# A change to a kernel

A Trainium2 kernel in raw Bass. Each change is traced through the code before it is run; then its result is given, and at the end why.

## The inputs

From the reference program:

~~~python
kernel_name = 'mk_vit_tower_d1_tok_img256_r4_304ad4'
~~~

The reference program's inputs, by name, type and shape:

~~~text
x: float32 [4, 64, 64, 64]
L0_tok_conv1_w: float32 [16, 64]
L0_tok_conv1_b: float32 [16]
L0_tok_bn_gamma: float32 [16]
L0_tok_bn_beta: float32 [16]
L0_tok_bn_mean: float32 [16]
L0_tok_bn_var: float32 [16]
L0_tok_conv2_w: float32 [9, 16]
L0_tok_conv2_b: float32 [9]
L0_attn_Wq: float32 [64, 64]
L0_attn_bq: float32 [64]
L0_attn_Wk: float32 [64, 64]
L0_attn_bk: float32 [64]
L0_attn_Wv: float32 [64, 64]
L0_attn_bv: float32 [64]
L0_ffn_router_w: float32 [32, 64]
L0_ffn_router_b: float32 [32]
L0_ffn_W1: float32 [32, 64, 16]
L0_ffn_b1: float32 [32, 16]
L0_ffn_W2: float32 [32, 16, 64]
L0_ffn_b2: float32 [32, 64]
~~~

## The kernel

This version passes the check below. Parts that the changes do not touch are left out, as marked.

~~~python
import numpy as np
import concourse.bass as bass
from concourse import mybir
from contextlib import ExitStack
F32 = mybir.dt.float32
BF16 = mybir.dt.bfloat16
I32 = mybir.dt.int32
ALU = mybir.AluOpType
ACT = mybir.ActivationFunctionType
AX_X = mybir.AxisListType.X
ds = bass.ds
B, C, IMG, W = 4, 64, 64, 64
O, TAPS = 16, 9
D = W
HH = 2
TILES = IMG // HH
S = TILES * 128
QB = 1024
BT = QB // 128
NQ = S // QB
BLOCKS = B * NQ
PAIRS = TILES // 2
E, H = 32, 16
FT = E * H // 128
RING = 4
GRING = NQ + 1
HRING = NQ + 2
SCALE = float(D) ** -0.5
# ... lines 29 to 34 left out
GUARD_STEPS = 4
# ... lines 36 to 39 left out
def columns(parts):
    at, out = 0, {}
    for name, n in parts.items():
        out[name] = (at, at + n)
        at += n
# ... lines 45 to 60 stand in the diff
HALF = PAIRS // 2
def attention(n, g):
# ... lines 63 to 81 stand in the diff
        12: at(5, "cc"),
        13: at(5, "cv"),
# ... lines 84 to 124 left out
        self.of, self.nth, self.earlier, self.before_block = {}, {}, {}, []
        held, count = {}, [0] * PLACES
# ... lines 127 to 138 left out
def vit_block_kernel(nc, x, once, kept, out):
    filters = nc.dram_tensor("filters", (BLOCKS, HH, TAPS, BT * W), F32).ap()
    choices = nc.dram_tensor("choices", (BLOCKS, E, 2, 512), BF16).ap()
    plan = whole_plan()
    places = Places(plan)
    with ExitStack() as ctx:
        def sb(name, shape, dt=F32):
            return ctx.enter_context(nc.sbuf_tensor(name, shape, dt))
        def sem(name):
            return ctx.enter_context(nc.semaphore(name))
        xin = sb("xin", [128, 2, TILES + 2, W])
        hres = sb("hres", [128, HRING * BT, D])
        tap_product = sb("tap_product", [128, 2, BT, W])
        conv1 = sb("conv1", [128, 2, 512])
        conv1_first = sb("conv1_first", [128, 512])
        table_loaded = sb("table_loaded", [1, 1])
        filters_sb = sb("filters_sb", [128, 2, 512])
        filter_ring = sb("filter_ring", [128, SLOTS, CHUNK, BT * W])
# ... lines 157 to 159 left out
        probs = sb("probs", [128, RING, QB])
# ... lines 161 to 169 left out
        chosen = sb("chosen", [128, FT, 2, 512], BF16)
# ... lines 171 to 174 left out
        ones = sb("ones", [128, 128])
        ident_bf = sb("ident_bf", [128, 128], BF16)
# ... lines 177 to 185 stand in the diff
        w = sb("w", [128, KEPT_N])
        conv1_w = sb("conv1_w", [128, 64])
        conv2_w = sb("conv2_w", [128, 64])
        w1 = sb("w1", [128, E * H])
        mask_w = sb("mask_w", [128, E * H], BF16)
        router_w = sb("router_w", [128, E])
        b2_parts = sb("b2_parts", [128, 2, D], BF16)
# ... lines 193 to 195 left out
        wqk = sb("wqk", [64, 2, 128])
# ... lines 197 to 204 stand in the diff
        w2 = keep["w2"].rearrange("p (f d) -> p f d", f=FT)
# ... lines 206 to 239 stand in the diff
        diag_ready, shifted_ready, shifted_copied = sem("diag_ready"), sem("shifted_ready"), sem("shifted_copied")
# ... lines 241 to 253 stand in the diff
            return g_copied[i % GRING], 32 * ((i - NQ) // GRING + 1)
        def image_rows(b, half, lo, hi):
# ... lines 256 to 261 stand in the diff
        def _(sp):
            def load_image(b, lo, hi, loaded, halves=range(HH)):
                for half in halves:
                    sp.dma_start(*image_rows(b, half, lo, hi)).then_inc(loaded, 16)
            def store_block(m):
                fin = f"fin@{m}"
                sp.wait_ge(drained[places.of[fin]], places.nth[fin])
                for half in range(HH):
                    rows = out.rearrange("b (c h q t) w -> b q h c (t w)", c=C, h=HH, q=NQ)
                    sp.dma_start(rows[m // NQ, m % NQ, half, :, :],
# ... lines 272 to 283 stand in the diff
                for c in range(2):
                    sp.dma_start(choices[i, :, c, :], onehot_t[64 * c:64 * c + E, :]).then_inc(choices_stored, 16)
                sp.wait_ge(choices_stored, 32 * (i - CHOSEN_BY_DMA[0] + 1))
                for f in range(FT):
                    rows = choices[i, f * 128 // H:(f + 1) * 128 // H, :, :].rearrange("e c n -> e (c n)")
                    sp.dma_start(chosen[:, f, :, :].rearrange("p c n -> p (c n)"),
# ... lines 290 to 303 stand in the diff
                g = f"g@{i}"
                sp.wait_ge(drained[places.of[g]], places.nth[g])
                for c in range(2):
                    part = g_t[:, i % GRING, :, half_of(c)]
                    sp.dma_start(part[rows_of(1 - c)], part[rows_of(c)]).then_inc(g_copied[i % GRING], 16)
# ... lines 309 to 327 stand in the diff
            spread_filters(NQ + 1)
# ... lines 329 to 353 left out
        def _(pool):
# ... lines 355 to 360 left out
            pool.drain()
            P.engine_nop().then_inc(constants_ready, 1)
# ... lines 363 to 377 stand in the diff
            pool.drain()
            P.tensor_scalar(centred_qk[:, :, D], wqk[:, :, 0], 1.0 / BIAS_AT, None,
                            ALU.mult).then_inc(qk_weights_ready, 1)
            part = g_tile[0:64, :, 0:32]
# ... lines 382 to 388 left out
            pool.drain()
            P.tensor_scalar(centred_qk[:, :, 0], row_mean[:, :], -1.0 / D, None, ALU.mult)
            P.tensor_scalar(row_mean[:, :], row_mean[:, :], 1.0 / D, None, ALU.mult)
# ... lines 392 to 398 stand in the diff
            pool.drain()
            P.tensor_tensor(b2_rest[:, 0, :], keep["b2"][0:E, :], b2_bf[:, 0, :], ALU.subtract)
            pool.drain()
# ... lines 402 to 407 left out
            for r in range(2):
# ... lines 409 to 411 left out
                pool.drain()
                P.tensor_copy(b2_parts[64 * r:64 * r + E, 1, :], b2_bf[:, 2, :])
                pool.drain()
# ... lines 415 to 425 stand in the diff
                P.tensor_copy(mask_w[64 * r:64 * r + E, :], load["mask"][0:E])
                pool.drain()
            P.engine_nop().then_inc(pool_weights_ready, 1)
        @block.tensor
        def _(pe):
            T = nc.tensor
            def wait_free(fill):
                if places.earlier[fill]:
                    wait_drained(places.earlier[fill])
            def wait_drained(fill):
                pe.wait_ge(drained[places.of[fill]], places.nth[fill])
# ... lines 437 to 443 stand in the diff
                    pe.wait_ge(power_read, k)
# ... lines 445 to 453 left out
            def turn(tiles, ident=ident):
                for j in range(BT // 2):
                    for h in range(2):
                        for a in range(2):
                            last = T.matmul(both[rows_of(a), h, j * 64:(j + 1) * 64], tiles[2 * j + a][rows_of(h)],
                                            ident[rows_of(h), rows_of(h)], start=True, stop=True)
                return last
            def fill(full):
# ... lines 462 to 471 stand in the diff
                k = places.of[full]
                mine, done = place[k], filled[k]
                par, q = i // NQ % 2, i % NQ
# ... lines 475 to 487 stand in the diff
                        pe.wait_ge(conv_weights_ready, 1)
                    for b in sorted({k // NQ for k in blocks_with(i)}):
                        pe.wait_ge(x_loaded[b % 2], 32 * (b // 2 + 1))
                    for k in blocks_with(i):
                        for r in range(2):
                            c = r ^ (k - i)
                            last = T.matmul(both[rows_of(c), r, :], conv1_w[rows_of(r), :],
                                            xin[rows_of(r), k // NQ % 2, k % NQ * BT + 1:(k % NQ + 1) * BT + 1, :],
                                            start=True, stop=True)
# ... lines 497 to 502 stand in the diff
                            last = T.matmul(both[rows_of(b), r, :], conv2_w[rows_of(r), :], conv1[rows_of(r), b, :],
# ... lines 504 to 511 stand in the diff
                    else:
                        pe.wait_ge(xn_ready, i + 1)
                        src = keys[:, par, q * BT:(q + 1) * BT, :]
                    last = turn([src[:, t, :] for t in range(BT)])
# ... lines 516 to 522 stand in the diff
                            cols = slice(0, 512) if i < NQ else half_of(c)
                            last = T.matmul(both[rows_of(c), r, 0:cols.stop - cols.start],
# ... lines 525 to 589 left out
            def score(n, g, c):
                i, k = attention(n, g)
                for r in range(2):
                    for h in range(2):
                        last = T.matmul(scores[rows_of(h), c, r * 512:(r + 1) * 512],
                                        keys_t[rows_of(r), i // NQ % 2, k * 128 + 64 * h:k * 128 + 64 * h + 64],
                                        g_t[rows_of(r), i % GRING, c, :], start=True, stop=True)
                return last
            def into_z(n, g):
                i, k = attention(n, g)
                for r in range(2):
                    for h in range(2):
                        for c in range(2):
                            last = T.matmul(z_ps[rows_of(c), h, :], keys[rows_of(h), i // NQ % 2, 2 * k + r, :],
                                            probs[rows_of(h), (2 * g + c) % RING, r * 512:(r + 1) * 512],
                                            start=(begins(n, g) and r == 0), stop=(ends(n, g) and r == 1))
                return last
            def usual_score(n, g):
                for c in range(2):
                    unit = (n * PAIRS + g) * 2 + c
                    if unit > 1:
                        pe.wait_ge(probs_ready, unit - 1)
                    score(n, g, c).then_inc(scores_ready, 1)
            def usual_weigh(n, g):
                if begins(n, g) and (n or g):
                    if n < 2:
                        pe.wait_ge(z_kept, 2 * n + g // HALF)
                    else:
# ... lines 618 to 639 stand in the diff
                        pe.wait_ge(g_tile_ready, (r + 16 * b) * 2 + (u + 1))
# ... lines 641 to 656 left out
                                 start=False, stop=True).then_inc(shifted_ready, 1)
# ... lines 658 to 664 stand in the diff
                for q in range(NQ):
# ... lines 666 to 668 left out
            def shift_if_needed(b):
# ... lines 670 to 692 stand in the diff
                    if n < 2 and i == 0 and k % (PAIRS // NQ) == 0:
                        wait_drained(f"xt@{k // (PAIRS // NQ)}")
                    if k == 0:
                        wait_drained(f"g@{i}")
# ... lines 697 to 703 stand in the diff
                at_once = n < 2 and g == HALF
                if at_once:
                    usual_weigh(n, g - 1)
                for full in names:
# ... lines 708 to 736 stand in the diff
                    A.copy(z_part[:, 2 * n + g // HALF - 1, :, :], z_ps[:, :, :]).then_inc(z_kept, 1)
            def drain(full):
                name, i = split(full)
                if name.startswith("pow"):
# ... lines 741 to 743 left out
                    if k > GUARD_STEPS + 1:
                        A.copy(norm[:, :], z_ps[:, 0, k % 2 * DB:k % 2 * DB + 1]).then_inc(power_read, 1)
                        return
# ... lines 747 to 755 stand in the diff
                    A.copy(o2_sb[:, :], place[k][:, 0, :]).then_inc(lower_copied, 1)
# ... lines 757 to 761 left out
                mine, done = place[k], drained[k]
                turned = both[:, :, 0:BT // 2 * 64].rearrange("p h (j n) -> p h j n", n=64)
# ... lines 764 to 776 stand in the diff
                elif name == "xt":
                    A.copy(in_order(keys_t[:, i // NQ % 2, i % NQ * 512:(i % NQ + 1) * 512]), turned).then_inc(done, 1)
# ... lines 779 to 794 left out
            def exponentiate(n, g):
                for c in range(2):
                    unit = (n * PAIRS + g) * 2 + c
                    act.wait_ge(scores_ready, unit + 1)
# ... lines 799 to 813 stand in the diff
                        if t or u:
# ... lines 815 to 830 left out
                act.drain()
            def shift_if_needed(b):
# ... lines 833 to 879 stand in the diff
            MINE = ("tap", "pz", "o2", "fin")
            def settle():
                dve.drain()
            def wide(v, n):
                return v.unsqueeze(v.ndim).broadcast_to([*v.shape, n])
            def rsqrt(dst, v, half):
# ... lines 886 to 898 left out
                settle()
# ... lines 900 to 909 stand in the diff
                V.reduce_sum(total, squares[:, :, :], AX_X)
                settle()
                V.tensor_scalar(var, total, 1.0 / D, EPS, ALU.mult, ALU.add)
                settle()
# ... lines 914 to 925 stand in the diff
                best = stat[:, 5, :]
# ... lines 927 to 934 left out
                settle()
# ... lines 936 to 954 stand in the diff
                    V.tensor_tensor(z_part[:, 0, :, :], z_part[:, 0, :, :], z_part[:, 2, :, :], ALU.add)
# ... lines 956 to 969 left out
            def drain(full):
# ... lines 971 to 976 left out
                if name.startswith("sum"):
                    part = int(name[3:])
                    slot, before = slot_of(i, part)
                    settle()
                    if part == 0:
# ... lines 982 to 995 stand in the diff
                    dve.wait_ge(choices_loaded, 16 * FT * (i - CHOSEN_BY_DMA[0] + 1))
                    dve.wait_ge(filled[k], places.nth[full])
# ... lines 998 to 1008 left out
                mine, done = place[k], drained[k]
                if full == "tap0@0":
                    dve.wait_ge(x_first_loaded, 32)
# ... lines 1012 to 1020 stand in the diff
                    rows = h2[:, i % 2, :, :].rearrange("p (j a) w -> p a j w", a=2)
                    V.reciprocal(rs, sums[:, :, :, D])
                    settle()
                    for a in range(2):
# ... lines 1025 to 1030 stand in the diff
                    write_normalised(y_block).then_inc(y_ready, 1)
# ... lines 1032 to 1067 left out
            def shift_if_needed(b):
                dve.wait_ge(flag_ready, 1)
                if b == 0:
                    dve.wait_ge(pool_weights_ready, 1)
                with dve.If(dve.value_load(flag[0:1, 0:1], min_val=0, max_val=1)):
                    find_max(b)
                with dve.Else():
                    dve.sem_inc(max_scores_read, 4 * TILES)
                    dve.sem_inc(diag_ready, S // 512)
# ... lines 1077 to 1100 left out
        lo, hi = at[name]
# ... lines 1102 to 1127 left out
    w2c = np.zeros((4, HH, O, TAPS, HH, C), np.float32)
# ... lines 1129 to 1137 left out
    once = _pack(dict(w2c=w2c.reshape(128, -1), w1m=twice(w1m, 0), w1b=twice(w1s, 0),
                      mask=mask.reshape(E, E * H), rm=twice(rm, 0), rb=twice(rs, 0),
                      wvm=value_diag(vm, 1.0), wvb=value_diag(vs, 0.0),
                      wqm=twice(qm.T, 1), wqb=twice(qs.T, 1), wkm=twice(km.T, 1), wkb=twice(ks.T, 1)),
                 ONCE_AT, ONCE_N)
    w2 = a["L0_ffn_W2"].reshape(FT, 128, D).transpose(1, 0, 2)
    kept = _pack(dict(ident=np.eye(128, dtype=np.float32), w1c=w1c.reshape(128, 128), w2=w2,
                      b2=a["L0_ffn_b2"], desc=np.tile(np.arange(E, 0, -1, dtype=np.float32), (128, 1)),
                      bn=np.tile(bn, (8, 1)), b2c=np.tile(a["L0_tok_conv2_b"][order], (128, 1)), e0=e0),
                 KEPT_AT, KEPT_N)
# ... lines 1148 to 1154 left out
~~~

## The check

Each version is built for the chip and then run in the instruction-level simulator with its race detector on. The run must end, and the outputs must be finite and agree with the reference within bounds. A version can fail by a data race, a semaphore race, a deadlock, NaN or inf, wrong values, a read of memory that it has not written, or a refusal by the build. The simulator fills memory that was never written with NaN and refuses most reads of bytes that still belong to an earlier tile.

## Change 1, to the kernel above

~~~diff
--- before.py
+++ after.py
@@ -45,16 +45,17 @@
     return out, at
 ONCE_AT, ONCE_N = columns(ONCE)
 KEPT_AT, KEPT_N = columns(KEPT)
-NONE = ("sum", "ln", "pow", "aw", "z")
+NONE = ("sum", "ln", "pow", "z", "add", "ask", "keep")
 CHOSEN_BY_DMA = range(3, BLOCKS - 2)
-USUAL, FIRST_TAP, TAP_PLACES = 0, 1, 6
+USUAL, FIRST_TAP, TAP_PLACES = 0, 1, 4
 AT_THE_END = {f"{name}@{BLOCKS - 2}": k for name, k in (("hid0", 7), ("hid1", 8), ("hid2", 7), ("hid3", 8), ("o2", 9))}
 AT_THE_END |= {f"{name}@{BLOCKS - 1}": k for name, k in (("hid1", 7), ("hid2", 8), ("o2", 9))}
 PLACES = 10
-WARM_UP = 8
+WARM_UP, KEEP_WARM = 8, 14
 CHUNK = 3
 CHUNKS = TAPS // CHUNK
 SLOTS = 2
+SPARE = SLOTS
 PAIRED = range(1, BLOCKS, 2)
 def at(i, names):
     return [f"{n}@{i}" for n in names.split()] if 0 <= i < BLOCKS else []
@@ -63,19 +64,19 @@
     if n > 1:
         return n, g
     return g // HALF, n * HALF + g % HALF
-ASKED = PAIRS // NQ - 1
 def begins(n, g):
     return g == 0 or n < 2 and g == HALF
 def ends(n, g):
     return g == PAIRS - 1 or n < 2 and g == HALF - 1
 def opening_groups():
-    first = "tap0 tap1 tap2 tap3 tap4 tap5"
     return {
-        -1: [*at(0, "c1 " + first), *at(1, "cc cv"), *at(0, "tap6 tap7 tap8 pow0 aw pow1 pow2"), *at(3, "cc"),
-             *at(0, "pow3 pow4 pow5 pow6"), *at(3, "cv"), *at(0, "xt g")],
+        -1: [*at(0, "c1 tap0 tap1 tap2 tap3"), *at(1, "cc"), *at(0, "tap4 add0 tap5 add1 pow0 tap6 add2"), *at(1, "cv"),
+             *at(0, "tap7 add3 pow1 tap8 add4 pow2 aw add5 pow3 add6 pow4 add7 pow5 add8 pow6 ask keep xt g")],
         0: at(1, "sum0 sum1 sum2 ln"),
         3: at(1, "xt"),
         4: [*at(1, "g"), *at(2, "sum0 sum1 sum2 ln")],
+        5: at(3, "cc"),
+        6: at(3, "cv"),
         HALF: at(3, "sum0 sum1 sum2 ln"),
         10: at(2, "xt"),
         11: at(2, "g"),
@@ -177,9 +178,8 @@
         centred_qk = sb("centred_qk", [64, 2, DB])
         row_mean = sb("row_mean", [64, 2])
         power = sb("power", [DB, 2, DB])
-        first_scale = sb("first_scale", [128, 1])
         flag = sb("flag", [128, 1], I32)
-        norm, judged = sb("norm", [128, 1]), sb("judged", [128, 1])
+        norm = sb("norm", [128, 1])
         g_tile = sb("g_tile", [128, 2, 128])
         max4 = sb("max4", [128, 2, 4])
         neg_max = sb("neg_max", [128, TILES])
@@ -197,8 +197,13 @@
         a_w = sb("a_w", [128, 128])
         bn = sb("bn", [128, 8])
         centred, squares = tap_product[:, 0], tap_product[:, 1]
+        spare_slot = chosen[:, :, :, :].rearrange("p f c n -> p (f c n)").bitcast(F32)[:, 0:CHUNK * BT * W].rearrange(
+            "p (t n) -> p t n", t=CHUNK)
+        first_products = [probs[:, t // 2, t % 2 * 512:t % 2 * 512 + 512].rearrange("p (r w) -> p r w", w=W)
+                          for t in range(TAPS - 1)] + [squares]
         diag = hidden[:, 0, :, :].rearrange("p u (j n) -> p u j n", j=4)
         staged = hidden[:, :, :, :].rearrange("p f c n -> p (f c n)")[:, 0:ONCE_N]
+        tap_weights = staged[:, 0:3 * 128].rearrange("p (k c) -> p k c", k=3)
         load = {n: staged[:, a:z] for n, (a, z) in ONCE_AT.items()}
         keep = {n: w[:, a:z] for n, (a, z) in KEPT_AT.items()}
         ident = keep["ident"]
@@ -206,34 +211,35 @@
         scores = ctx.enter_context(nc.psum_tensor("scores", [128, 2, QB], F32))
         z_ps = ctx.enter_context(nc.psum_tensor("z_ps", [128, 2, 512], F32))
         both = ctx.enter_context(nc.psum_tensor("both", [128, 2, 512], F32))
+        first_h = z_ps[:, 1, :].rearrange("p (r w) -> p r w", w=W)
         score_banks = [scores[:, c, :].rearrange("p (u n) -> p u n", u=2) for c in range(2)]
         place = [both, *(score_banks[c][:, u, :] for c in range(2) for u in range(2)), z_ps[:, 0, :], z_ps[:, 1, :],
                  *score_banks, z_ps]
-        kept_loaded, once_loaded, once_rest_loaded = sem("kept_loaded"), sem("once_loaded"), sem("once_rest_loaded")
+        kept_loaded, once_rest_loaded = sem("kept_loaded"), sem("once_rest_loaded")
+        tap_weights_loaded, conv2_w_loaded, ident_loaded = sem("tap_weights_loaded"), sem("conv2_w_loaded"), sem("ident_loaded")
+        h_ready, h_read, h_kept = sem("h_ready"), sem("h_read"), sem("h_kept")
         kept_first_loaded, qk_loaded = sem("kept_first_loaded"), sem("qk_loaded")
         x_first_loaded = sem("x_first_loaded")
         x_loaded = [sem("x_loaded0"), sem("x_loaded1")]
-        qk_weights_ready, a_written, a_ready = sem("qk_weights_ready"), sem("a_written"), sem("a_ready")
+        qk_weights_ready = sem("qk_weights_ready")
         bn_ready, conv_weights_ready = sem("bn_ready"), sem("conv_weights_ready")
         ones_ready = sem("ones_ready")
         constants_ready, pool_weights_ready = sem("constants_ready"), sem("pool_weights_ready")
         filled = [sem(f"filled{k}") for k in range(PLACES)]
         drained = [sem(f"drained{k}") for k in range(PLACES)]
         scores_ready, probs_ready, pv_done = sem("scores_ready"), sem("probs_ready"), sem("pv_done")
-        scores_ready_again, probs_ready_again = sem("scores_ready_again"), sem("probs_ready_again")
-        pv_done_again = sem("pv_done_again")
         z_copied = sem("z_copied")
         z_kept = sem("z_kept")
-        filters_stored = sem("filters_stored")
-        filters_loaded = [sem(f"filters_loaded{k}") for k in range(SLOTS)]
-        filters_used = [sem(f"filters_used{k}") for k in range(SLOTS)]
+        first_filters_stored, filters_stored = sem("first_filters_stored"), sem("filters_stored")
+        filters_loaded = [sem(f"filters_loaded{k}") for k in range(SLOTS + 1)]
+        filters_used = [sem(f"filters_used{k}") for k in range(SLOTS + 1)]
         xn_ready, upper_hidden = sem("xn_ready"), sem("upper_hidden")
         lower_copied = sem("lower_copied")
         choices_stored, choices_loaded = sem("choices_stored"), sem("choices_loaded")
         y_ready, onehot_ready = sem("y_ready"), sem("onehot_ready")
         out_stored = [sem("out_stored0"), sem("out_stored1")]
         centred_ready, power_written, power_read = sem("centred_ready"), sem("power_written"), sem("power_read")
-        flag_ready, first_scale_ready = sem("flag_ready"), sem("first_scale_ready")
+        flag_ready = sem("flag_ready")
         g_tile_ready = sem("g_tile_ready")
         g_copied = [sem(f"g_copied{k}") for k in range(GRING)]
         max_scores_ready, max_scores_read = sem("max_scores_ready"), sem("max_scores_read")
@@ -241,13 +247,25 @@
         block = ctx.enter_context(nc.Block())
         def groups_of(n):
             return [(g, plan[n].get(g, [])) for g in range(-1, PAIRS + 1)]
+        def load_tap_weights(engine, quarter):
+            rows = slice(32 * quarter, 32 * quarter + 32)
+            mine = len(range(quarter, TAPS, 4))
+            taps = once[rows, 0:3 * 4 * 128].rearrange("p (k i c) -> p k i c", k=3, i=4)[:, 0:mine, quarter, :]
+            engine.dma_start(tap_weights[rows, 0:mine, :], taps).then_inc(tap_weights_loaded, 16)
+        asked = plan[0][-1].index("ask@0")
+        def behind_ask():
+            return [(g, names[asked + 1:] if g < 0 else names) for g, names in groups_of(0)]
         def blocks_with(i):
             return [k for k in (i, i + 1) if k < BLOCKS]
         def filters_stored_with(i):
-            return 16 * HH * min(i + i % 2, BLOCKS - 1)
+            return 16 * HH * (min(i + i % 2, BLOCKS - 1) - 1)
         def slot_of(i, part):
             nth = (i - 1) * CHUNKS + part
-            return nth % SLOTS, nth // SLOTS
+            if nth <= SPARE:
+                return nth, 0
+            return (nth - 1) % SLOTS, (nth - 1) // SLOTS
+        def slot_rows(slot):
+            return spare_slot if slot == SPARE else filter_ring[:, slot, :, :]
         def half_of(c):
             return slice(256 * c, 256 * c + 256)
         def g_copies(i):
@@ -256,6 +274,14 @@
             r0, r1 = max(lo, 1 - half), min(hi, TILES + 2 - half)
             i0 = half * TILES + r0 - 1
             return xin[half * C:(half + 1) * C, b % 2, r0:r1, :], x[b, :, i0:i0 + r1 - r0, :]
+        def tap_shift(t):
+            return divmod([4, 0, 1, 2, 3, 5, 6, 7, 8][t], 3)
+        def tap_columns(t):
+            dw = tap_shift(t)[1]
+            return max(0, 1 - dw), min(W, W + 1 - dw)
+        def residual(i):
+            slot = i % HRING
+            return hres[:, slot * BT:(slot + 1) * BT, :]
         def rows_of(r):
             return slice(64 * r, 64 * r + 64)
         @block.sync
@@ -272,12 +298,14 @@
                                  out_sb[half * C:(half + 1) * C, m % 2, :, :].rearrange("c t w -> c (t w)")
                                  ).then_inc(out_stored[m % 2], 16)
             def store_filters(i):
+                for k in blocks_with(i):
+                    store_filters_of(i, k)
+            def store_filters_of(i, k):
                 cv = f"cv@{i}"
                 sp.wait_ge(drained[places.of[cv]], places.nth[cv])
-                for k in blocks_with(i):
-                    for half in range(HH):
-                        sp.dma_start(filters[k, half, :, :], filters_sb[half * 64:half * 64 + TAPS, half ^ (k - i), :]
-                                     ).then_inc(filters_stored, 16)
+                for half in range(HH):
+                    sp.dma_start(filters[k, half, :, :], filters_sb[half * 64:half * 64 + TAPS, half ^ (k - i), :]
+                                 ).then_inc(first_filters_stored if k == 1 else filters_stored, 16)
             def spread_choices(i):
                 ot = f"ot@{i}"
                 sp.wait_ge(drained[places.of[ot]], places.nth[ot])
@@ -290,14 +318,17 @@
                                  rows.unsqueeze(1).broadcast_to([128 // H, H, 2 * 512])
                                  ).then_inc(choices_loaded, 16)
             def spread_filters(i, parts=range(CHUNKS)):
-                sp.wait_ge(filters_stored, filters_stored_with(i))
+                if i == 1:
+                    sp.wait_ge(first_filters_stored, 16 * HH)
+                else:
+                    sp.wait_ge(filters_stored, filters_stored_with(i))
                 for part in parts:
                     slot, before = slot_of(i, part)
                     if before:
                         sp.wait_ge(filters_used[slot], before)
                     for half in range(HH):
                         rows = filters[i, half, part * CHUNK:(part + 1) * CHUNK, :]
-                        sp.dma_start(filter_ring[half * C:(half + 1) * C, slot, :, :],
+                        sp.dma_start(slot_rows(slot)[half * C:(half + 1) * C],
                                      rows.unsqueeze(0).broadcast_to([C, CHUNK, BT * W])
                                      ).then_inc(filters_loaded[slot], 16)
             def copy_queries(i):
@@ -309,19 +340,24 @@
             def load_next_image(n):
                 sp.wait_ge(xn_ready, NQ * (n // NQ + 1))
                 load_image(n // NQ + 2, 0, TILES + 2, x_loaded[n // NQ % 2])
-            first, taps, rest_of_it = KEPT_AT["b2c"][1], ONCE_AT["w2c"][1], ONCE_AT["wkb"][1]
+            first, ident_end = KEPT_AT["b2c"][1], KEPT_AT["ident"][1]
+            taps, rest_of_it = ONCE_AT["w2c"][1], ONCE_AT["wkb"][1]
             sp.dma_start(w[:, 0:first], kept[:, 0:first]).then_inc(kept_first_loaded, 16)
             load_image(0, 0, BT + 2, x_first_loaded, [0])
-            sp.dma_start(staged[:, 0:taps], once[:, 0:taps]).then_inc(once_loaded, 16)
+            load_tap_weights(sp, 0)
+            load_tap_weights(sp, 2)
             sp.dma_start(staged[0:D, taps:rest_of_it], once[0:D, taps:rest_of_it]).then_inc(qk_loaded, 16)
+            sp.dma_start(w[:, first:ident_end], kept[:, first:ident_end]).then_inc(ident_loaded, 16)
             load_image(0, BT + 2, TILES + 2, x_loaded[0])
-            sp.dma_start(w[:, first:], kept[:, first:]).then_inc(kept_loaded, 16)
+            sp.dma_start(w[:, ident_end:], kept[:, ident_end:]).then_inc(kept_loaded, 16)
+            store_filters_of(1, 1)
+            spread_filters(1)
+            store_filters_of(1, 2)
             load_image(1, 0, TILES + 2, x_loaded[1])
             sp.dma_start(staged[:, rest_of_it:], once[:, rest_of_it:]).then_inc(once_rest_loaded, 16)
-            store_filters(1)
+            spread_filters(2)
             store_filters(3)
-            for i in range(1, NQ):
-                spread_filters(i)
+            spread_filters(3)
             spread_filters(NQ)
             load_next_image(1)
             store_filters(NQ + 1)
@@ -363,15 +399,8 @@
             pool.wait_ge(kept_first_loaded, 16)
             for r in range(2):
                 P.tensor_copy(conv1_w[rows_of(r), 0:O], keep["w1c"][rows_of(r), r * O:(r + 1) * O])
-            pool.wait_ge(once_loaded, 16)
-            for r in range(2):
-                P.tensor_copy(conv2_w[64 * r:64 * r + O, 0:TAPS],
-                              load["w2c"][64 * r:64 * r + O].rearrange("p (t c) -> p t c", c=128)[:, :, 0])
             pool.drain()
             P.engine_nop().then_inc(conv_weights_ready, 1)
-            P.memset(mask_w[:, :], 0.0)
-            P.memset(b2_parts[:, :, :], 0.0)
-            pool.drain()
             pool.wait_ge(qk_loaded, 16)
             P.tensor_tensor(wqk[:, 0, :], load["wqm"][0:64], load["wqb"][0:64], ALU.subtract)
             P.tensor_tensor(wqk[:, 1, :], load["wkm"][0:64], load["wkb"][0:64], ALU.subtract)
@@ -392,7 +421,12 @@
             pool.drain()
             P.tensor_tensor(centred_qk[:, :, 1:D], wqk[:, :, 1:D], row_mean[:, :].unsqueeze(2).broadcast_to([64, 2, D - 1]),
                             ALU.subtract).then_inc(centred_ready, 1)
+            pool.wait_ge(power_read, GUARD_STEPS + 3)
+            P.tensor_scalar(flag[:, :], norm[:, :], 1.0, 0.0, ALU.is_le, ALU.is_equal).then_inc(flag_ready, 1)
+            P.memset(mask_w[:, :], 0.0)
+            P.memset(b2_parts[:, :, :], 0.0)
             pool.wait_ge(kept_loaded, 16)
+            pool.wait_ge(ident_loaded, 16)
             P.tensor_copy(ident_bf[:, :], ident)
             pool.drain()
             P.tensor_copy(b2_bf[:, 0, :], keep["b2"][0:E, :])
@@ -415,11 +449,6 @@
             pool.wait_ge(once_rest_loaded, 16)
             P.tensor_tensor(wv_w[:, :], load["wvm"], load["wvb"], ALU.subtract)
             P.tensor_tensor(router_w[:, :], load["rm"], load["rb"], ALU.subtract)
-            pool.wait_ge(power_read, GUARD_STEPS + 3)
-            P.tensor_scalar(judged[:, :], norm[:, :], 1.0, None, ALU.is_le)
-            pool.drain()
-            P.tensor_scalar(first_scale[:, :], judged[:, :], SCALE, None, ALU.mult).then_inc(first_scale_ready, 1)
-            P.tensor_scalar(flag[:, :], judged[:, :], -1.0, 1.0, ALU.mult, ALU.add).then_inc(flag_ready, 1)
             pool.wait_ge(xn_ready, 2)
             P.tensor_tensor(w1[:, :], load["w1m"], load["w1b"], ALU.subtract)
             for r in range(2):
@@ -437,7 +466,6 @@
             def power_step(k):
                 if k == 0:
                     pe.wait_ge(centred_ready, 1)
-                    wait_drained("tap4@0")
                     T.matmul(z_ps[0:DB, 0, 0:DB], centred_qk[:, 0, :], centred_qk[:, 1, :], start=True,
                              stop=True).then_inc(power_written, 1)
                 else:
@@ -462,10 +490,17 @@
                 name, i = split(full)
                 if name.startswith("pow"):
                     power_step(int(name[3:]))
-                elif name == "aw":
-                    wait_drained("tap5@0")
-                    T.matmul(z_ps[:, 1, 0:128], wqk[:, 0, :], wqk[:, 1, :], start=True,
-                             stop=True).then_inc(a_written, 1)
+                elif name.startswith("add"):
+                    t = int(name[3:])
+                    if t == 0:
+                        pe.wait_ge(ident_loaded, 16)
+                    wait_drained(f"tap{t}@0")
+                    lo, hi = tap_columns(t)
+                    for r in range(2):
+                        last = T.matmul(first_h[rows_of(r), :, lo:hi], ident[rows_of(r), rows_of(r)],
+                                        first_products[t][rows_of(r), :, lo:hi], start=(t == 0), stop=(t == TAPS - 1))
+                    if t == TAPS - 1:
+                        last.then_inc(h_ready, 1)
                 if name.startswith(NONE):
                     return
                 wait_free(full)
@@ -475,13 +510,15 @@
                 if name == "c1":
                     pe.wait_ge(x_first_loaded, 32)
                     T.matmul(mine[:, 0, :], keep["w1c"], xin[:, 0, 1:BT + 1, :], start=True, stop=True).then_inc(done, 1)
+                elif name == "aw":
+                    T.matmul(mine[:, 0, 0:128], wqk[:, 0, :], wqk[:, 1, :], start=True, stop=True).then_inc(done, 1)
                 elif name.startswith("tap"):
                     t = int(name[3:])
                     if t == 0:
-                        pe.wait_ge(once_loaded, 16)
+                        pe.wait_ge(tap_weights_loaded, 16 * 4)
                         wait_drained("c1@0")
                     rows = slice(32 * (t % 4), 32 * (t % 4) + 32)
-                    T.matmul(mine, load["w2c"][rows, t * 128:(t + 1) * 128], conv1_first[rows, :], start=True,
+                    T.matmul(mine, tap_weights[rows, t // 4, :], conv1_first[rows, :], start=True,
                              stop=True).then_inc(done, 1)
                 elif name == "cc":
                     if i == 1:
@@ -497,6 +534,8 @@
                     last.then_inc(done, 1)
                 elif name == "cv":
                     wait_drained(f"cc@{i}")
+                    if i == 1:
+                        pe.wait_ge(conv2_w_loaded, 32)
                     for k in blocks_with(i):
                         for r in range(2):
                             b = r ^ (k - i)
@@ -504,8 +543,6 @@
                                             start=True, stop=True)
                     last.then_inc(done, 1)
                 elif name in ("xt", "yt"):
-                    if full == "xt@0":
-                        pe.wait_ge(kept_loaded, 16)
                     if name == "yt":
                         pe.wait_ge(y_ready, i + 1)
                         src = y_block[:, :, :]
@@ -516,7 +553,7 @@
                     last.then_inc(done, 1)
                 elif name == "g":
                     if full == "g@0":
-                        pe.wait_ge(a_ready, 1)
+                        wait_drained("aw@0")
                     wait_drained(f"xt@{i}")
                     for r in range(2):
                         for c in range(2):
@@ -618,22 +655,6 @@
                         pe.wait_ge(z_copied, n)
                 pe.wait_ge(probs_ready, (n * PAIRS + g) * 2 + 2)
                 into_z(n, g).then_inc(pv_done, 1)
-            def attend_again():
-                into_z(0, HALF - 1)
-                for g in range(ASKED + 1):
-                    for c in range(2):
-                        if g or c:
-                            pe.wait_ge(probs_ready_again, max(1, 2 * g + c - 1))
-                        score(0, g, c).then_inc(scores_ready_again, 1)
-                    if g:
-                        pe.wait_ge(probs_ready_again, 2 * g)
-                        into_z(0, g - 1).then_inc(pv_done_again, 1)
-                pe.wait_ge(probs_ready_again, 2 * ASKED + 2)
-                into_z(0, ASKED).then_inc(pv_done_again, 1)
-                for g in range(ASKED + 1, PAIRS):
-                    usual_score(0, g)
-                    if g > ASKED + 1:
-                        usual_weigh(0, g - 1)
             def find_max(b):
                 def tile(r):
                     for u in range(2):
@@ -658,7 +679,10 @@
                 for k, count in enumerate(places.before_block[max(1, NQ * b)]):
                     if count:
                         pe.wait_ge(drained[k], count)
-                pe.wait_ge(probs_ready, max(2 * PAIRS * NQ * b, 2 * ASKED + 2))
+                if b:
+                    pe.wait_ge(probs_ready, 2 * PAIRS * NQ * b)
+                else:
+                    pe.wait_ge(kept_loaded, 16)
                 tile(0)
                 with pe.Fori(1, TILES // 2) as r:
                     tile(r)
@@ -670,23 +694,19 @@
                 pe.wait_ge(flag_ready, 1)
                 with pe.If(pe.value_load(flag[0:1, 0:1], min_val=0, max_val=1)):
                     if b == 0:
-                        usual_weigh(0, ASKED)
-                        for g, names in groups_of(0):
-                            if g >= ASKED:
-                                for full in names:
-                                    fill(full)
+                        for _, names in behind_ask():
+                            for full in names:
+                                fill(full)
                     find_max(b)
                     if b == 0:
-                        attend_again()
+                        for g, _ in behind_ask():
+                            group(0, g, [])
                 with pe.Else():
                     pe.sem_inc(max_scores_ready, 4 * TILES)
                     pe.sem_inc(shifted_ready, S // 512)
                     if b == 0:
-                        for full in plan[0][ASKED]:
-                            fill(full)
-                        for g, names in groups_of(0):
-                            if g > ASKED:
-                                group(0, g, names)
+                        for g, names in behind_ask():
+                            group(0, g, names)
             def group(n, g, names):
                 if n < BLOCKS and 0 <= g < PAIRS:
                     i, k = attention(n, g)
@@ -697,7 +717,7 @@
                         if i >= NQ:
                             pe.wait_ge(*g_copies(i))
                     if n == 0 and g == 0:
-                        pe.wait_ge(flag_ready, 1)
+                        pe.wait_ge(h_kept, 1)
                     usual_score(n, g)
                 if g == 0 and n:
                     usual_weigh(n - 1, PAIRS - 1)
@@ -708,29 +728,31 @@
                     fill(full)
                 if n < BLOCKS and 0 < g < PAIRS and not at_once:
                     usual_weigh(n, g - 1)
+            def warm(count, where):
+                for _ in range(count):
+                    T.matmul(where, ones[:, :], ones[:, :], start=True, stop=True)
             pe.wait_ge(ones_ready, 1)
-            for _ in range(WARM_UP):
-                T.matmul(both[:, 0, 0:128], ones[:, :], ones[:, :], start=True, stop=True)
+            warm(WARM_UP, both[:, 0, 0:128])
             pe.wait_ge(kept_first_loaded, 16)
-            for n in range(BLOCKS + 1):
+            for full in plan[0][-1][:asked]:
+                fill(full)
+            warm(KEEP_WARM, both[:, 1, 0:128])
+            shift_if_needed(0)
+            pe.wait_ge(pool_weights_ready, 1)
+            for n in range(1, BLOCKS + 1):
                 b = n // NQ
-                if n % NQ == 0 and 0 < b < B:
+                if n % NQ == 0 and b < B:
                     wait_drained(f"xt@{n + NQ - 1}")
                     wait_drained(f"g@{n + NQ - 1}")
                     for k in range(n, n + NQ):
                         pe.wait_ge(*g_copies(k))
                     shift_if_needed(b)
                 for g, names in groups_of(n):
-                    if n or g < ASKED:
-                        group(n, g, names)
-                if n == 0:
-                    group(0, ASKED, [])
-                    shift_if_needed(0)
-                    pe.wait_ge(pool_weights_ready, 1)
+                    group(n, g, names)
         @block.scalar
         def _(act):
             A = nc.scalar
-            MINE = ("c1", "cc", "cv", "xt", "yt", "g", "lg", "ot", "hid")
+            MINE = ("aw", "c1", "cc", "cv", "xt", "yt", "g", "lg", "ot", "hid")
             def keep_part(n, g):
                 if begins(n, g) and 0 < n * PAIRS + g < 2 * PAIRS:
                     act.wait_ge(pv_done, n * PAIRS + g)
@@ -747,9 +769,9 @@
                     A.activation(power[:, k % 2, 0:cols], z_ps[0:DB, 0, k % 2 * DB:k % 2 * DB + cols],
                                  ACT.Square if k == GUARD_STEPS else ACT.Copy,
                                  scale=1.0 if k else 1.0 / SAFE_VALUE).then_inc(power_read, 1)
-                elif name == "aw":
-                    act.wait_ge(a_written, 1)
-                    A.copy(a_w[:, :], z_ps[:, 1, 0:128]).then_inc(a_ready, 1)
+                elif full == "keep@0":
+                    act.wait_ge(h_read, 1)
+                    A.copy(residual(0), first_h).then_inc(h_kept, 1)
                 if name == "o2" and i >= BLOCKS - 2:
                     k = places.of[full]
                     act.wait_ge(filled[k], places.nth[full])
@@ -764,13 +786,17 @@
                 def in_order(cols):
                     return cols.rearrange("p (j h n) -> p h j n", h=2, n=64)
                 act.wait_ge(filled[k], places.nth[full])
-                if name == "c1":
+                if name == "aw":
+                    A.copy(a_w[:, :], mine[:, 0, 0:128]).then_inc(done, 1)
+                elif name == "c1":
                     A.activation(conv1_first[:, :], mine[:, 0, :], ACT.Relu, bias=bn[:, 1:2],
                                  scale=bn[:, 0:1]).then_inc(done, 1)
                 elif name == "cc":
                     A.activation(conv1[:, :, :], both[:, :, :], ACT.Relu, bias=bn[:, 1:2],
                                  scale=bn[:, 0:1]).then_inc(done, 1)
                 elif name == "cv":
+                    if i == NQ - 1:
+                        act.wait_ge(first_filters_stored, 16 * HH)
                     if i > 1:
                         act.wait_ge(filters_stored, filters_stored_with(i - 1))
                     A.copy(filters_sb[:, :, :], both[:, :, :]).then_inc(done, 1)
@@ -799,15 +825,8 @@
                     if unit >= RING:
                         act.wait_ge(pv_done, (unit - RING) // 2 + 1)
                     A.activation(probs[:, unit % RING, :], scores[:, c, :], ACT.Exp,
-                                 scale=first_scale[:, 0:1] if n == 0 and g <= ASKED else SCALE).then_inc(probs_ready, 1)
+                                 scale=SCALE).then_inc(probs_ready, 1)
                 keep_part(n, g)
-            def exponentiate_again(g, c):
-                unit = 2 * g + c
-                act.wait_ge(scores_ready_again, unit + 1)
-                if unit >= RING:
-                    act.wait_ge(pv_done_again, (unit - RING) // 2 + 1)
-                A.activation(probs[:, unit % RING, :], scores[:, c, :], ACT.Exp,
-                             scale=SCALE).then_inc(probs_ready_again, 1)
             def find_max(b):
                 def tile(r, t):
                     for u in range(2):
@@ -833,47 +852,42 @@
                 act.wait_ge(flag_ready, 1)
                 with act.If(act.value_load(flag[0:1, 0:1], min_val=0, max_val=1)):
                     if b == 0:
-                        for g, names in groups_of(0):
-                            if g >= ASKED:
-                                for full in names:
-                                    drain(full)
+                        for _, names in behind_ask():
+                            for full in names:
+                                drain(full)
                     find_max(b)
                     if b == 0:
-                        for g in range(ASKED + 1):
-                            for c in range(2):
-                                exponentiate_again(g, c)
-                        act.wait_ge(pv_done_again, ASKED + 1)
-                        for g in range(ASKED + 1, PAIRS):
-                            exponentiate(0, g)
+                        for g, _ in behind_ask():
+                            group(0, g, [])
                 with act.Else():
                     act.sem_inc(g_tile_ready, TILES)
                     act.sem_inc(shifted_copied, S // 512)
                     if b == 0:
-                        for full in plan[0][ASKED]:
-                            drain(full)
-                        for g, names in groups_of(0):
-                            if g > ASKED:
-                                group(0, g, names)
+                        for g, names in behind_ask():
+                            group(0, g, names)
             def group(n, g, names):
                 if n < BLOCKS and 0 <= g < PAIRS:
-                    if n == 0 and g == 0:
-                        act.wait_ge(first_scale_ready, 1)
                     exponentiate(n, g)
                 for full in names:
                     drain(full)
             act.dma_start(*image_rows(0, 1, 0, BT + 2)).then_inc(x_first_loaded, 16)
+            load_tap_weights(act, 1)
+            load_tap_weights(act, 3)
             act.wait_ge(constants_ready, 1)
+            for r in range(2):
+                rows = slice(64 * r, 64 * r + O)
+                act.dma_start(conv2_w[rows, 0:TAPS], once[rows, 0:TAPS * 128].rearrange("p (t c) -> p t c", c=128)[:, :, 0],
+                              allow_slow_non_contiguous=True).then_inc(conv2_w_loaded, 16)
             A.activation(table_loaded[:, :], ones[0:1, 0:1], ACT.Relu)
             act.wait_ge(bn_ready, 1)
-            for n in range(BLOCKS + 1):
-                if n % NQ == 0 and 0 < n // NQ < B:
+            for full in plan[0][-1][:asked]:
+                drain(full)
+            shift_if_needed(0)
+            for n in range(1, BLOCKS + 1):
+                if n % NQ == 0 and n // NQ < B:
                     shift_if_needed(n // NQ)
                 for g, names in groups_of(n):
-                    if n or g < ASKED:
-                        group(n, g, names)
-                if n == 0:
-                    group(0, ASKED, [])
-                    shift_if_needed(0)
+                    group(n, g, names)
         @block.vector
         def _(dve):
             V = nc.vector
@@ -900,10 +914,12 @@
                 V.scalar_tensor_tensor(dst, half, 9.0 / 16.0, dst, ALU.add, ALU.mult)
                 settle()
             total, var, scratch, rstd = (stat[:, k, :] for k in range(4))
-            def normalise(src):
+            def normalise(src, src_read=None):
                 V.reduce_sum(total, src, AX_X)
                 settle()
-                V.scalar_tensor_tensor(centred[:, :, :], wide(total, D), -1.0 / D, src, ALU.mult, ALU.add)
+                less = V.scalar_tensor_tensor(centred[:, :, :], wide(total, D), -1.0 / D, src, ALU.mult, ALU.add)
+                if src_read is not None:
+                    less.then_inc(src_read, 1)
                 settle()
                 V.tensor_tensor(squares[:, :, :], centred[:, :, :], centred[:, :, :], ALU.mult)
                 settle()
@@ -914,12 +930,9 @@
                 rsqrt(rstd, var, scratch)
             def write_normalised(dst):
                 return V.tensor_tensor(dst[:, :, 1:D], centred[:, :, 1:D], wide(rstd, D - 1), ALU.mult)
-            def residual(i):
-                slot = i % HRING
-                return hres[:, slot * BT:(slot + 1) * BT, :]
-            def layernorm(i):
-                settle()
-                normalise(residual(i))
+            def layernorm(i, src, src_read=None):
+                settle()
+                normalise(src, src_read)
                 write_normalised(keys[:, i // NQ % 2, i % NQ * BT:(i % NQ + 1) * BT, :]).then_inc(xn_ready, 1)
             def first_best(i):
                 dve.wait_ge(drained[places.of[f"lg@{i}"]], places.nth[f"lg@{i}"])
@@ -936,19 +949,23 @@
                 for u in range(2):
                     last = V.tensor_tensor(onehot[:, :, u, :], pick[:, :, :], wide(best, E), ALU.is_equal)
                 last.then_inc(onehot_ready, 1)
-            def tap(i, t, source, sources_free):
-                mine, par, q = residual(i), i // NQ % 2, i % NQ
-                dh, dw = divmod([4, 0, 1, 2, 3, 5, 6, 7, 8][t], 3)
-                lo, hi = max(0, 1 - dw), min(W, W + 1 - dw)
+            def product(i, t, source, dst):
+                par, q = i // NQ % 2, i % NQ
+                dh, dw = tap_shift(t)
+                lo, hi = tap_columns(t)
                 flt = source.rearrange("p (r w) -> p r w", w=W)[:, :, lo:hi]
                 pix = xin[:, par, q * BT + dh:(q + 1) * BT + dh, lo + dw - 1:hi + dw - 1]
-                dst = mine if t == 0 else tap_product[:, t % 2, :, lo:hi]
-                product = V.scalar_tensor_tensor(dst, flt, keep["b2c"][:, t:t + 1], pix, ALU.add, ALU.mult)
+                return V.scalar_tensor_tensor(dst[:, :, lo:hi], flt, keep["b2c"][:, t:t + 1], pix, ALU.add, ALU.mult)
+            def tap(i, t, source, sources_free):
+                mine = residual(i)
+                lo, hi = tap_columns(t)
+                dst = mine if t == 0 else tap_product[:, t % 2]
+                last = product(i, t, source, dst)
                 if sources_free is not None:
-                    product.then_inc(sources_free, 1)
+                    last.then_inc(sources_free, 1)
                 settle()
                 if t:
-                    V.tensor_tensor(mine[:, :, lo:hi], mine[:, :, lo:hi], dst, ALU.add)
+                    V.tensor_tensor(mine[:, :, lo:hi], mine[:, :, lo:hi], dst[:, :, lo:hi], ALU.add)
             def whole_z(i):
                 if i == 0:
                     dve.wait_ge(z_kept, 3)
@@ -982,14 +999,18 @@
                         dve.wait_ge(x_loaded[i // NQ % 2], 32 * (i // NQ // 2 + 1))
                     dve.wait_ge(filters_loaded[slot], 32 * (before + 1))
                     for t in range(CHUNK):
-                        tap(i, part * CHUNK + t, filter_ring[:, slot, t, :],
+                        tap(i, part * CHUNK + t, slot_rows(slot)[:, t, :],
                             filters_used[slot] if t == CHUNK - 1 else None)
                     return
                 if name == "lg":
                     first_best(i)
                     return
                 if name == "ln":
-                    layernorm(i)
+                    layernorm(i, residual(i))
+                    return
+                if full == f"add{TAPS - 1}@0":
+                    dve.wait_ge(h_ready, 1)
+                    layernorm(0, first_h, h_read)
                     return
                 if name.startswith("hid") and i in CHOSEN_BY_DMA:
                     f, k = int(name[3:]), places.of[full]
@@ -1012,9 +1033,7 @@
                 dve.wait_ge(filled[k], places.nth[full])
                 if name.startswith("tap"):
                     t = int(name[3:])
-                    tap(i, t, mine, done)
-                    if t == TAPS - 1:
-                        layernorm(i)
+                    product(i, t, mine, first_products[t]).then_inc(done, 1)
                 elif name == "pz":
                     sums = both[:, :, 0:BT // 2 * 65].rearrange("p a (j w) -> p a j w", w=65)
                     rs = stat[:, 4, :].rearrange("p (a j) -> p a j", a=2)
@@ -1025,6 +1044,8 @@
                         last = V.tensor_tensor(rows[:, a], sums[:, a, :, 0:D], wide(rs[:, a], D), ALU.mult)
                     last.then_inc(done, 1)
                     settle()
+                    if i == 0:
+                        dve.wait_ge(h_kept, 1)
                     V.tensor_tensor(h2[:, i % 2, :, :], h2[:, i % 2, :, :], residual(i), ALU.add)
                     settle()
                     normalise(h2[:, i % 2, :, :])
~~~

### Trace

1. The diff, in order.
- Plan: `NONE`, `TAP_PLACES` 6→4, `SPARE`, new names `add0..8`, `ask`, `keep`; cc@3 and cv@3 move to groups 5 and 6.
- Buffers: `first_scale` and `judged` go. `spare_slot` lies over `chosen`, `first_products` over `probs` and `squares`, `tap_weights` over `staged`, `first_h` over `z_ps` bank 1.
- Semaphores: tap, conv2_w and ident loads split; `h_ready`, `h_read`, `h_kept`, `first_filters_stored`; a third filter slot.
- SP: load order, stores split for block 1.
- Pool: conv2_w copy removed, flag computed earlier.
- PE: `add` matmuls, aw in `both`, `warm(14)`, shift before group 0.
- ACT: aw, keep, conv2_w DMAs.
- DVE: products without sums, layernorm from PSUM.

2. Sizes. TILES = 32, S = 4096, NQ = 4, BLOCKS = 16, PAIRS = 16, FT = 4. `chosen` has 4·2·512 bf16 = 8192 bytes = 2048 fp32; `spare_slot` takes 3·8·64 = 1536. It fits. `first_products` t = 0..7 lie at probs slot t//2, halves 0 and 512, each 512 fp32; t = 8 is `tap_product[:, 1]`. No overlap.

3. Tap weights. `once[rows, 0:1536]` viewed as k, i, c, taking `[:, 0:mine, quarter]`, gives tap 4k+quarter. Quarter 0 has taps 0, 4, 8 (mine = 3), the others two. The matmul reads `tap_weights[rows, t // 4, :]` with rows 32·(t%4), for t = 8: quarter 0, k = 2. Matches. The wait of 64 covers all four DMAs, so one queue overtaking another does not matter. The q/k weights load begins at column 1152, past 384.

4. conv2_w. The DMAs follow `act.wait_ge(constants_ready, 1)`, which follows the pool's drain; the unchanged memsets of that prefix are left out. Each covers 16 rows × 9 single elements, the same ones that the old copy took. PE waits `conv2_w_loaded` 32 before cv@1. This is slow, and flagged as such.

5. Products. Does an add read columns nobody wrote? `product` writes `dst[:, :, lo:hi]`, the add reads the same `lo:hi` from `tap_columns(t)`. Tap 0 has shift 4, dw = 1, lo = 0, hi = 64, so `start=True` covers every column and the later narrower ones accumulate. Each add waits for drained tap t. Ident arrives by `ident_loaded`, provided ident follows b2c in KEPT; that table is left out.

6. Bank of `first_h`. The two matmuls r = 0 and 1 use row tiles 0 and 64 and write partitions 0-63 and 64-127 of one bank. Is this a collision or a clear of the other group's bits? The Trainium skill's page "PSUM — Partial Sum Buffer" states that `first_mm` clears only the quadrants written, and measured row-tile collisions on one bank × quadrant. These quadrants are disjoint, so bits and data are independent. The vendor's sentence quoted there is stricter about row tiles in one bank, and the other printed paired-row matmuls give each row tile its own bank; some risk stays here.

7. Power steps use `z_ps` bank 0, adds bank 1. The old wait on tap4 guarded place 5, which four tap places (1..4) no longer touch. Closed.

8. aw and warming. aw takes `both`; `wait_free` should make it wait for cv@1, the previous fill of that place (Places partly left out). ACT reads only bank 0 for aw. `warm(KEEP_WARM, both[:, 1, 0:128])` writes bank 1, whose last reader was cv@1, already drained. xt@0 waits for aw. g@0 waits `drained` of aw, so `a_w` is written.

9. Readers of `first_h`. DVE waits `h_ready`; its reduce and subtract read the bank, the latter increments `h_read`; ACT waits for it, copies to hres and raises `h_kept`. PE waits `h_kept` before the first score, hence before into_z rewrites the bank. DVE waits `h_kept` before adding `residual(0)` in pz@0. `squares` is rewritten only after `h_ready`, past add8's read. ACT's first exp on probs waits for a score issued after add8, and matmuls complete in order.

10. Filter slots. `slot_of`: nth 0→(0,0), 1→(1,0), 2→(2,0), 3→(0,1), 4→(1,1), 5→(0,2). Block 2 part 0 waits used[0] ≥ 1, part 2 waits used[0] ≥ 2, given by sum0@2, itself fed by nth 3. No cycle. The spare slot is read by sum2@1; the DMA into `chosen` first occurs for block 3 behind its one-hot, which DVE produces much later.

11. Stored counts. cv@1 gives block 1 → first sem 32, block 2 → `filters_stored` 32. with(2) = 32·1; with(3) = with(4) = 96 after blocks 2, 3, 4; with(15) = 14·32 = 448 for blocks 2..15. ACT's cv@3 has i = NQ−1 = 3 and waits first 32 and with(2) = 32, so `filters_sb` is free. cv@5 waits 96.

12. SP deadlock? Image 1 and the rest of once are issued before spread_filters(2), which blocks on sum0@2. cc@3 needs image 1 for block 4: already issued. store_filters(3) waits cv@3, at group 6, which depends on nothing later on SP. Closed.

13. Flag. `(norm <= 1) == 0` is 1 when the norm exceeds 1, the old 1−judged; NaN also gives 1. power_read reaches 7 after pow6, whose copy writes norm. PE pow0 waits only centred_ready, earlier on Pool. Pool later waits xn_ready 2, which needs ln@1 in group 0; PE waits pool_weights_ready only after block 0 in both branches. DVE's shift(0) waits for pool weights; its unchanged call site is left out, and must sit after ln@1 as before.

14. Branches. In If, the names behind ask (keep, xt, g and later groups) are filled, then find_max, then attention with `[]`; Else interleaves them. Both give equal semaphore totals, and ACT mirrors PE. keep@0 is in both, so h_kept is always raised. find_max waits for `kept_loaded` at b = 0 and for block-0 drains, so ACT's keep is finished first.

15. Removed waits. `kept_loaded` before xt@0 guarded ident, now covered by add0's wait. The `once_loaded` users are all gone. mask_w's memset is followed by a Pool drain before its copies.

16. Weighing. The counts, slots and orderings all close. The riskiest new access is the pair of row-tile matmuls into `z_ps` bank 1; disjoint quadrants close it. Its later reads are closed by `h_read` and `h_kept`. The forecast is a pass, with a bank conflict as the main remaining danger.

Verdict before the run: it passes the check (chance of passing: 77 in 100).

### Result

The version passed the check. It also gave the right result on a Trainium2 chip.

## Why change 1 passed

A near version failed with a data race:

~~~text
PsumBankConflict: PSUM bank conflict (core 0): DVE READ(z_ps) and the earlier Activation READ(z_ps) both use PSUM bank 5, partitions 0-31, and nothing orders them: the earlier instruction is Activation instruction #17 and engine DVE is only synchronized with Activation instructions through #15.
Prior Instruction I-9331 : ACT TensorCopy wait:S[h_ready]>=1 out=[dt.float32@hres_set:[[3072, 128], [1, 512]]] in=[dt.float32@z_ps_set+512:[[1024, 128], [1, 512]]]  update:S[h_kept]++1
Current Instruction I-11695 : DVE TensorReduce out=[dt.float32@stat_set:[[64, 128], [1, 8]]] in=[dt.float32@z_ps_set+512:[[1024, 128], [64, 8], [1, 64]]] op=AluOpType.add axis=AxisListType.X 
~~~

From that version to this one:

~~~diff
--- before.py
+++ after.py
@@ -46,5 +46,5 @@
 ONCE_AT, ONCE_N = columns(ONCE)
 KEPT_AT, KEPT_N = columns(KEPT)
-NONE = ("sum", "ln", "pow", "z", "add", "ask")
+NONE = ("sum", "ln", "pow", "z", "add", "ask", "keep")
 CHOSEN_BY_DMA = range(3, BLOCKS - 2)
 USUAL, FIRST_TAP, TAP_PLACES = 0, 1, 4
@@ -72,5 +72,5 @@
     return {
         -1: [*at(0, "c1 tap0 tap1 tap2 tap3"), *at(1, "cc"), *at(0, "tap4 add0 tap5 add1 pow0 tap6 add2"), *at(1, "cv"),
-             *at(0, "tap7 add3 pow1 tap8 add4 pow2 aw add5 pow3 add6 pow4 add7 pow5 add8 pow6 ask xt g")],
+             *at(0, "tap7 add3 pow1 tap8 add4 pow2 aw add5 pow3 add6 pow4 add7 pow5 add8 pow6 ask keep xt g")],
         0: at(1, "sum0 sum1 sum2 ln"),
         3: at(1, "xt"),
@@ -218,5 +218,5 @@
         kept_loaded, once_rest_loaded = sem("kept_loaded"), sem("once_rest_loaded")
         tap_weights_loaded, conv2_w_loaded, ident_loaded = sem("tap_weights_loaded"), sem("conv2_w_loaded"), sem("ident_loaded")
-        h_ready, h_kept = sem("h_ready"), sem("h_kept")
+        h_ready, h_read, h_kept = sem("h_ready"), sem("h_read"), sem("h_kept")
         kept_first_loaded, qk_loaded = sem("kept_first_loaded"), sem("qk_loaded")
         x_first_loaded = sem("x_first_loaded")
@@ -770,6 +770,6 @@
                                  ACT.Square if k == GUARD_STEPS else ACT.Copy,
                                  scale=1.0 if k else 1.0 / SAFE_VALUE).then_inc(power_read, 1)
-                elif full == f"add{TAPS - 1}@0":
-                    act.wait_ge(h_ready, 1)
+                elif full == "keep@0":
+                    act.wait_ge(h_read, 1)
                     A.copy(residual(0), first_h).then_inc(h_kept, 1)
                 if name == "o2" and i >= BLOCKS - 2:
@@ -915,8 +915,10 @@
                 settle()
             total, var, scratch, rstd = (stat[:, k, :] for k in range(4))
-            def normalise(src):
+            def normalise(src, src_read=None):
                 V.reduce_sum(total, src, AX_X)
                 settle()
-                V.scalar_tensor_tensor(centred[:, :, :], wide(total, D), -1.0 / D, src, ALU.mult, ALU.add)
+                less = V.scalar_tensor_tensor(centred[:, :, :], wide(total, D), -1.0 / D, src, ALU.mult, ALU.add)
+                if src_read is not None:
+                    less.then_inc(src_read, 1)
                 settle()
                 V.tensor_tensor(squares[:, :, :], centred[:, :, :], centred[:, :, :], ALU.mult)
@@ -929,7 +931,7 @@
             def write_normalised(dst):
                 return V.tensor_tensor(dst[:, :, 1:D], centred[:, :, 1:D], wide(rstd, D - 1), ALU.mult)
-            def layernorm(i, src):
-                settle()
-                normalise(src)
+            def layernorm(i, src, src_read=None):
+                settle()
+                normalise(src, src_read)
                 write_normalised(keys[:, i // NQ % 2, i % NQ * BT:(i % NQ + 1) * BT, :]).then_inc(xn_ready, 1)
             def first_best(i):
@@ -1009,5 +1011,5 @@
                 if full == f"add{TAPS - 1}@0":
                     dve.wait_ge(h_ready, 1)
-                    layernorm(0, first_h)
+                    layernorm(0, first_h, h_read)
                     return
                 if name.startswith("hid") and i in CHOSEN_BY_DMA:
~~~

The delicate place is `first_h`, bank 1 of `z_ps`, which two engines read after the adds: DVE in `layernorm(0, first_h, h_read)` and ACT in `A.copy(residual(0), first_h)`. The rule, from the PSUM skill page and enforced by the message, is that two engines must not access one bank and quadrant at once, reads against reads included.

The passing version holds through `act.wait_ge(h_read, 1)`. `less.then_inc(src_read, 1)` fires on the subtraction, the last DVE read of the bank, and the reduce is finished by the `settle()` before it. ACT therefore copies only after both reads. `h_kept` then holds back the first `score`, and so `into_z`, and DVE's add of `residual(0)`.

In the near version ACT waited for `h_ready` only, as did DVE. The message names that pair: I-9331, ACT reading `z_ps_set+512` after `h_ready`, and I-11695, the DVE reduce of the same bytes. `scores` fills banks 0 to 3, so bank 5 is the second bank of `z_ps`. The copy now runs as `keep@0`, behind `ask`, on both branches; the likely purpose is to keep ACT's `pow6` copy from waiting on DVE.

The trace in hindsight. The forecast was right. Step 9 decided it: it follows `h_ready`, `h_read` and `h_kept` in order and names both DVE reads. Step 16 ranked the row-tile pair as riskiest and named `h_read` only as closing the later reads, while the near run failed for want of `h_read`. Recounted: slots (0,1), (1,1), (0,2) for block 2; stored counts 32, 96, 448; `power_read` 7. Steps 2, 5, 8 and 13 rest partly on left-out lines (the buffers' other users, the KEPT table, `Places`, the DVE call site), step 4 on the left-out memset prefix. The checker run and the chip's right result settle step 6's doubt for this kernel: two row tiles wrote disjoint quadrants of one bank without trouble.

To carry over. When a change makes a second engine read a PSUM bank directly, check that a semaphore orders the two readers against each other; a shared wait on the producer leaves read against read in one bank and quadrant unordered.
